# A change to a kernel

A Trainium2 kernel in Tile. Each change is traced through the code before it is run; then its result is given, and at the end why.

## The inputs

The reference program's inputs, by name, type and shape:

~~~text
x: float32 [64, 128, 256]
ctx_1024: float32 [64, 128, 256]
mask_BxS2_ik0: int32 [64, 128]
g_xattn: float32 [1]
g_ffn: float32 [1]
L0_xattn_Wq: float32 [256, 256]
L0_xattn_bq: float32 [256]
L0_xattn_Wk: float32 [256, 256]
L0_xattn_bk: float32 [256]
L0_xattn_Wv: float32 [256, 256]
L0_xattn_bv: float32 [256]
L0_ffn_Wg: float32 [8, 256]
L0_ffn_W1: float32 [8, 512, 256]
L0_ffn_W2: float32 [8, 256, 512]
L0_ffn_W3: float32 [8, 512, 256]
~~~

## The kernel

This version passes the check below. Parts that the changes do not touch are left out, as marked.

~~~python
import math
from contextlib import ExitStack
import concourse.bass as bass
import concourse.tile as tile
from concourse import bass_isa, mybir
from concourse._compat import with_exitstack
from concourse.masks import make_identity
# ... lines 8 to 13 stand in the diff
AX = mybir.AxisListType
PSUM = bass.MemoryType.PSUM
DRAM = bass.MemoryType.DRAM
P = 128
B, S, D = 64, 128, 256
N = B * S
H, DH = 16, 16
E, HID = 8, 512
CAP = N // E
GB = 4
NG = B // GB
GT = GB * S
ROW = D + E
EPS = 1e-5
SCALE = 1.0 / math.sqrt(10.0)
FAR = 16384.0
@with_exitstack
def gated_xattn_moe_kernel(
    ctx: ExitStack,
    tc: tile.TileContext,
    x: bass.AP,
    ctxT: bass.AP,
    mask: bass.AP,
    g_xattn: bass.AP,
    g_ffn: bass.AP,
    wq: bass.AP,
    bq: bass.AP,
    wk: bass.AP,
    bk: bass.AP,
    wv: bass.AP,
    bv: bass.AP,
    wg: bass.AP,
    w1: bass.AP,
    w2: bass.AP,
    w3: bass.AP,
    consts: bass.AP,
    out: bass.AP,
):
    nc = tc.nc
# ... lines 53 to 80 stand in the diff
    nc.vector.memset(ones_bf, 1.0)
    before = cp.tile([P, P], F32, name="before")
    nc.gpsimd.memset(before, 1.0)
    nc.gpsimd.affine_select(
        out=before, in_=before, compare_op=ALU.is_gt, fill=0.0, base=0,
        pattern=[[1, P]], channel_multiplier=-1,
    )
    before_bf = cp.tile([P, P], BF16, name="before_bf")
# ... lines 89 to 96 stand in the diff
        w1_sb = wp.tile([P, 2, HID], F32, name="w1_sb", tag="w1")
        w3_sb = wp.tile([P, 2, HID], F32, name="w3_sb", tag="w3")
        w2_sb = wp.tile([P, HID // P, D], F32, name="w2_sb", tag="w2")
        nc.sync.dma_start(out=w1_sb, in_=w1[e])
        nc.sync.dma_start(out=w3_sb, in_=w3[e])
        nc.sync.dma_start(out=w2_sb, in_=w2[e])
        wts[e] = (w1_sb, w3_sb, w2_sb)
    def split_expert(e):
        pairs = []
        for i, t in enumerate(wts.pop(e)):
            h = wp.tile(list(t.shape), F32R, name=f"wh{i}", tag=f"wh{i}")
            l = wp.tile(list(t.shape), F32R, name=f"wl{i}", tag=f"wl{i}")
            for c in range(2):
                cs = slice(c * t.shape[1] // 2, (c + 1) * t.shape[1] // 2)
                nc.scalar.copy(h[:, cs], t[:, cs])
# ... lines 112 to 306 stand in the diff
    lo = cp.tile([P, E, B], BF16, name="lo")
    hi = cp.tile([P, E, B], BF16, name="hi")
    it8 = cp.tile([P, E], BF16, name="it8")
    it128w = cp.tile([P, P, 16], BF16, name="it128w")
    tile0 = cp.tile([P, B], BF16, name="tile0")
    part = cp.tile([P, 1], F32, name="part")
    with tc.tile_pool(name="sel", bufs=1) as sl, tc.tile_pool(
        name="sel2", bufs=2
    ) as sl2, tc.tile_pool(name="ps_sel", bufs=1, space=PSUM) as ps_sel, tc.tile_pool(
        name="ps_cnt", bufs=2, space=PSUM
    ) as ps_cnt:
        nc.gpsimd.iota(it8, pattern=[[1, E]], base=0, channel_multiplier=0,
                       allow_small_or_imprecise_dtypes=True)
        nc.gpsimd.iota(it128w, pattern=[[1, P], [0, 16]], base=0, channel_multiplier=0,
                       allow_small_or_imprecise_dtypes=True)
        nc.gpsimd.iota(tile0, pattern=[[P, B]], base=0, channel_multiplier=0,
                       allow_small_or_imprecise_dtypes=True)
        nc.gpsimd.iota(part, pattern=[[0, 1]], base=0, channel_multiplier=1,
                       allow_small_or_imprecise_dtypes=True)
        carry = sl.tile([P, E, B], F32, name="carry")
        nc.gpsimd.memset(carry, 1.0)
        nc.gpsimd.memset(carry[:, :, 0:1], 0.0)
        def wide(t):
            return t.unsqueeze(2).to_broadcast([P, E, B])
        top = sl.tile([P, E], F32, name="top")
        nc.vector.tensor_reduce(top, scores, AX.X, ALU.max)
        gtop = sl.tile([P, E], F32, name="gtop")
        nc.gpsimd.partition_all_reduce(gtop, top, P, bass_isa.ReduceOp.max)
        ex = sl.tile([P, E, B], F32, name="ex")
        nc.vector.tensor_tensor(ex, scores, wide(gtop), ALU.subtract)
        nc.scalar.activation(ex, ex, AF.Exp)
        exT = sl.tile([P, B, E], F32, name="exT")
        nc.scalar.copy(exT, ex.rearrange("p e t -> p t e"))
        nc.sync.dma_start(
            out=table[:, D:ROW].rearrange("(t p) e -> p t e", p=P), in_=exT
        )
        def reached(thr):
            cmp = sl2.tile([P, E, B], F32, name="cmp", tag="cmp")
            nc.vector.tensor_tensor(cmp, scores, wide(thr), ALU.is_ge)
            own = sl2.tile([P, E], F32, name="own", tag="own")
            nc.vector.tensor_reduce(own, cmp, AX.X, ALU.add)
            cnt = ps_cnt.tile([P, E], F32, name="cnt", tag="cnt")
            nc.tensor.matmul(cnt, ones, own, start=True, stop=True)
            return cnt
        zero = sl.tile([P, E], F32, name="zero")
        nc.vector.memset(zero, 0.0)
        cnt = reached(zero)
        thr = sl.tile([P, E], I32, name="thr")
        nc.vector.tensor_scalar(thr, cnt, CAP - 0.5, -1.0, ALU.is_lt, ALU.mult)
        for bit in range(30, -1, -1):
            cand = sl2.tile([P, E], I32, name="cand", tag="cand")
            nc.vector.tensor_scalar(cand, thr, 1 << bit, None, ALU.bitwise_xor)
            cnt = reached(cand.bitcast(F32))
            flip = sl2.tile([P, E], I32, name="flip", tag="flip")
            nc.vector.tensor_scalar(
                flip, cnt, CAP - 0.5, float(1 << bit), ALU.is_ge, ALU.mult
# ... lines 363 to 365 left out
        above = sl.tile([P, E, B], BF16, name="above")
        nc.vector.tensor_tensor(above, scores, wide(thr_f), ALU.is_gt)
        on = sl.tile([P, E, B], BF16, name="on")
        nc.vector.tensor_tensor(on, scores, wide(thr_f), ALU.is_equal)
        def ranks(sel, name):
            flat = sel.rearrange("p e t -> p (e t)")
            own = ps_sel.tile([P, E * B], F32, name=f"own_{name}")
            nc.tensor.matmul(own, before_bf, flat, start=True, stop=True)
            tot = ps_sel.tile([P, E * B], F32, name=f"tot_{name}")
            nc.tensor.matmul(tot, ones_bf, flat, start=True, stop=True)
            inc = sl.tile([P, E, B], F32, name=f"inc_{name}")
            incf = inc.rearrange("p e t -> p (e t)")
            nc.vector.tensor_tensor_scan(
                incf, carry.rearrange("p e t -> p (e t)"), tot, 0.0, ALU.mult, ALU.add
            )
            rank = sl.tile([P, E, B], F32, name=f"rank_{name}")
            rankf = rank.rearrange("p e t -> p (e t)")
            nc.vector.tensor_tensor(rankf, incf, tot, ALU.subtract)
            nc.vector.tensor_tensor(rankf, rankf, own, ALU.add)
# ... lines 385 to 388 left out
        nc.vector.tensor_copy(n_above, inc_a[:, :, B - 1])
        nc.vector.tensor_tensor(rank_o, rank_o, wide(n_above), ALU.add)
        def flat(t):
            return t.rearrange("p e t -> p (e t)")
        pos = sl.tile([P, E, B], F32, name="pos")
        nc.vector.scalar_tensor_tensor(
            flat(rank_a), flat(rank_a), FAR, flat(above), ALU.subtract, ALU.mult
        )
        nc.vector.scalar_tensor_tensor(
            flat(rank_o), flat(rank_o), FAR, flat(on), ALU.subtract, ALU.mult
        )
        nc.vector.scalar_tensor_tensor(
            flat(pos), flat(rank_a), FAR, flat(rank_o), ALU.add, ALU.add
        )
        exs = sl.tile([P, E, B], F32, name="exs")
        nc.vector.scalar_tensor_tensor(
            flat(exs), flat(pos), CAP - 0.5, flat(ex), ALU.is_lt, ALU.mult
        )
        zown = sl.tile([P, E], F32, name="zown")
        nc.vector.tensor_reduce(zown, exs, AX.X, ALU.add)
        z = ps_cnt.tile([P, E], F32, name="z", tag="cnt")
        nc.tensor.matmul(z, ones, zown, start=True, stop=True)
        nc.vector.reciprocal(tg_over_z, z)
        nc.vector.tensor_scalar(tg_over_z, tg_over_z, tg[:, 1:2], None, ALU.mult)
        pos_i = sl.tile([P, E, B], I32, name="pos_i")
        nc.vector.tensor_copy(pos_i, pos)
        hi_i = sl.tile([P, E, B], I32, name="hi_i")
        nc.vector.tensor_scalar(hi_i, pos_i, 7, None, ALU.logical_shift_right)
        lo_i = sl.tile([P, E, B], I32, name="lo_i")
# ... lines 418 to 420 left out
    NT = CAP // P
    HT = NT // 2
    NH = HID // P
    HW = HT * P
    with tc.tile_pool(name="idx", bufs=2) as ip, tc.tile_pool(
        name="hot", bufs=2
    ) as op, tc.tile_pool(name="rows", bufs=2 * NT) as rp, tc.tile_pool(
        name="ffn", bufs=2
    ) as fp, tc.tile_pool(name="ybuf", bufs=4) as yp, tc.tile_pool(
        name="ps_idx", bufs=1, space=PSUM
    ) as ps_idx, tc.tile_pool(name="ps_x", bufs=1, space=PSUM) as ps_x, tc.tile_pool(
        name="ps_h", bufs=2, space=PSUM
    ) as ps_h, tc.tile_pool(name="ps_y", bufs=2, space=PSUM) as ps_y:
        def gather(e):
            hot_hi = op.tile([P, B, NT], BF16, name="hot_hi", tag="hot_hi")
            nc.vector.tensor_tensor(
                hot_hi,
                hi[:, e, :].unsqueeze(2).to_broadcast([P, B, NT]),
                it8.unsqueeze(1).to_broadcast([P, B, NT]),
                ALU.is_equal,
            )
            val = op.tile([P, B, 2, NT], BF16, name="val", tag="val")
            nc.vector.tensor_tensor(
                val[:, :, 0, :], hot_hi,
                tile0.unsqueeze(2).to_broadcast([P, B, NT]), ALU.mult,
            )
            nc.vector.tensor_scalar(val[:, :, 1, :], hot_hi, part, None, ALU.mult)
            ps = ps_idx.tile([P, 2 * NT], F32, name="ps_i", tag="idx")
            LB = 16
            for q in range(B // LB):
                hot = op.tile([P, P, LB], BF16, name="hot_lo", tag="hot_lo")
                nc.vector.tensor_tensor(
                    hot,
                    lo[:, e, LB * q : LB * (q + 1)].unsqueeze(1).to_broadcast([P, P, LB]),
                    it128w[:, :, :LB],
                    ALU.is_equal,
                )
                for t in range(LB):
                    b = LB * q + t
                    nc.tensor.matmul(
                        ps, hot[:, :, t], val[:, b].rearrange("p a h -> p (a h)"),
                        start=(b == 0), stop=(b == B - 1),
                    )
            both = ip.tile([P, 2 * NT], F32, name="both", tag="both")
            nc.vector.tensor_copy(both, ps)
            idx = ip.tile([P, NT], I32, name="idx", tag="idx")
            nc.vector.tensor_tensor(idx, both[:, :NT], both[:, NT:], ALU.add)
            rows = []
            for t in range(NT):
                row = rp.tile([P, ROW], F32, name="row", tag="row")
                nc.gpsimd.indirect_dma_start(
                    out=row, out_offset=None, in_=table,
                    in_offset=bass.IndirectOffsetOnAxis(ap=idx[:, t : t + 1], axis=0),
                )
                rows.append(row)
            return idx, rows
        def turn(rows, half):
            mine = rows[half * HT : (half + 1) * HT]
            xh = fp.tile([P, 2, HW], F32R, name="xh", tag="xh")
            xl = fp.tile([P, 2, HW], F32R, name="xl", tag="xl")
            for c in range(2):
                ps = ps_x.tile([P, HW], F32, name="ps_xt", tag="xt")
                for t in range(HT):
                    nc.tensor.transpose(
                        ps[:, t * P : (t + 1) * P], mine[t][:, c * P : (c + 1) * P], ident
                    )
                nc.scalar.copy(xh[:, c, :], ps)
                nc.vector.tensor_tensor(xl[:, c, :], ps, xh[:, c, :].bitcast(F32), ALU.subtract)
            return xh, xl
        def up(w, x2):
# ... lines 491 to 494 left out
            for k in range(NH):
                ks = slice(k * P, (k + 1) * P)
                p1 = ps_h.tile([P, HW], F32, name="p1", tag="p1")
                p3 = ps_h.tile([P, HW], F32, name="p3", tag="p3")
                for ps, wh, wl in ((p1, w1h, w1l), (p3, w3h, w3l)):
                    n = 0
                    for a, b in ((wh, xh), (wl, xh), (wh, xl)):
                        for c in range(2):
                            nc.tensor.matmul(
                                ps, a[:, c, ks], b[:, c, :], start=(n == 0), stop=(n == 5)
# ... lines 505 to 508 left out
                hf = fp.tile([P, HW], F32, name="hf", tag="hf")
                nc.vector.tensor_tensor(hf, act, p3, ALU.mult)
                nc.scalar.copy(hh[:, k, :], hf)
                nc.vector.tensor_tensor(hl[:, k, :], hf, hh[:, k, :].bitcast(F32), ALU.subtract)
            return hh, hl
        def down(e, half, idx, rows, w, h2):
            w2h, w2l = w[2]
            hh, hl = h2
            for t in range(HT):
                n = half * HT + t
                py = ps_y.tile([P, D], F32, name="py", tag="py")
                i = 0
                for a, b in ((hh, w2h), (hl, w2h), (hh, w2l)):
                    for k in range(NH):
                        nc.tensor.matmul(
                            py, a[:, k, t * P : (t + 1) * P], b[:, k, :],
                            start=(i == 0), stop=(i == 3 * NH - 1),
                        )
                        i += 1
                y = yp.tile([P, D], F32, name="y", tag="y")
                nc.vector.tensor_scalar(
                    y, py, rows[n][:, D + e : D + e + 1], tg_over_z[:, e : e + 1],
                    ALU.mult, ALU.mult,
                )
                nc.gpsimd.indirect_dma_start(
                    out=out,
                    out_offset=bass.IndirectOffsetOnAxis(ap=idx[:, n : n + 1], axis=0),
                    in_=y, in_offset=None, compute_op=ALU.add,
                )
        ready = gather(0)
        w = split_expert(0)
        pend = None
        for e in range(E):
            idx, rows = ready
            for half in range(2):
                x2 = turn(rows, half)
                h2 = up(w, x2)
                if half == 0 and e + 1 < E:
                    load_expert(e + 1)
                    ready = gather(e + 1)
                    wn = split_expert(e + 1)
                if pend is not None:
                    down(*pend)
                pend = (e, half, idx, rows, w, h2)
            if e + 1 < E:
# ... lines 554 to 568 stand in the diff
    import concourse.bacc as bacc
    from concourse.bass_utils import run_bass_kernel_spmd
    v = {k: np.asarray(a) for k, a in inputs.items()}
    def halves(a):
        return a.reshape(*a.shape[:-2], a.shape[-2] // P, P, a.shape[-1]).swapaxes(-3, -2)
    ctx = v["ctx_1024"].reshape(NG, GB, S, 2, P).transpose(0, 4, 3, 1, 2).reshape(NG, P, 2, GT)
    given = {
        "x": v["x"].reshape(N, D),
        "ctxT": ctx,
        "mask": v["mask_BxS2_ik0"].reshape(1, N),
# ... lines 579 to 587 stand in the diff
        "w1": halves(v["L0_ffn_W1"].swapaxes(1, 2)),
        "w2": halves(v["L0_ffn_W2"].swapaxes(1, 2)),
        "w3": halves(v["L0_ffn_W3"].swapaxes(1, 2)),
        "consts": _consts(np, ml_dtypes),
    }
    nc = bacc.Bacc("TRN2", target_bir_lowering=False, num_devices=1)
    arrays, args = {}, []
    for name, a in given.items():
        a = np.ascontiguousarray(a)
        arrays[f"in_{name}"] = a
        args.append(
            nc.dram_tensor(
                f"in_{name}", a.shape, mybir.dt.from_np(a.dtype), kind="ExternalInput"
            ).ap()
        )
    args.append(nc.dram_tensor("out_0", (N, D), F32, kind="ExternalOutput").ap())
    with tile.TileContext(nc) as tc:
        gated_xattn_moe_kernel(tc, *args)
    r = run_bass_kernel_spmd(nc, [arrays], core_ids=[0])
    return np.asarray(r.results[0]["out_0"]).reshape(B, S, D)
~~~

## The check

Each version is built for the chip and then run in the instruction-level simulator with its race detector on. The run must end, and the outputs must be finite and agree with the reference within bounds. A version can fail by a data race, a semaphore race, a deadlock, NaN or inf, wrong values, a read of memory that it has not written, or a refusal by the build. The simulator fills memory that was never written with NaN and refuses most reads of bytes that still belong to an earlier tile. Tile gives a tile its slot at its first write; tiles of one tag take their slots in the order in which the code first writes them, while other ready work may be reordered; a deadlock over slots is found when the kernel is built.

## Change 1, to the kernel above

~~~diff
--- before.py
+++ after.py
@@ -8,6 +8,7 @@
 F32 = mybir.dt.float32
 F32R = mybir.dt.float32r
 BF16 = mybir.dt.bfloat16
+F16 = mybir.dt.float16
 I32 = mybir.dt.int32
 AF = mybir.ActivationFunctionType
 ALU = mybir.AluOpType
@@ -53,28 +54,9 @@
     cp = ctx.enter_context(tc.tile_pool(name="const", bufs=1))
     dram = ctx.enter_context(tc.tile_pool(name="dram", bufs=1, space=DRAM))
     table = dram.tile([N, ROW], F32, name="table")
-    cst = cp.tile([P, 3], F32, name="cst")
-    nc.sync.dma_start(out=cst, in_=consts)
-    wq_sb = cp.tile([P, 2, D], F32, name="wq_sb")
-    wk_sb = cp.tile([P, 2, D], F32, name="wk_sb")
-    wv_sb = cp.tile([P, 2, D], F32, name="wv_sb")
-    for t, src in ((wq_sb, wq), (wk_sb, wk), (wv_sb, wv)):
-        nc.scalar.dma_start(out=t, in_=src.rearrange("(c p) d -> p c d", p=P))
-    wg_sb = cp.tile([P, 2, E], F32, name="wg_sb")
-    nc.scalar.dma_start(out=wg_sb, in_=wg)
-    bq_sb = cp.tile([P, 2], F32, name="bq_sb")
-    nc.scalar.dma_start(out=bq_sb, in_=bq)
-    bk_sb = cp.tile([P, 2], F32, name="bk_sb")
-    nc.scalar.dma_start(out=bk_sb, in_=bk)
-    bv_sb = cp.tile([P, D], F32, name="bv_sb")
-    nc.scalar.dma_start(out=bv_sb, in_=bv.to_broadcast([P, D]))
-    gates = cp.tile([P, 2], F32, name="gates")
-    nc.scalar.dma_start(out=gates[:, 0:1], in_=g_xattn.to_broadcast([P, 1]))
-    nc.scalar.dma_start(out=gates[:, 1:2], in_=g_ffn.to_broadcast([P, 1]))
-    tg = cp.tile([P, 2], F32, name="tg")
-    nc.scalar.activation(tg, gates, AF.Tanh)
     ident = cp.tile([P, P], F32, name="ident")
     make_identity(nc, ident)
+    tg = cp.tile([P, 2], F32, name="tg")
     ones = cp.tile([P, P], F32, name="ones")
     nc.vector.memset(ones, 1.0)
     ones_bf = cp.tile([P, P], BF16, name="ones_bf")
@@ -89,8 +71,6 @@
     nc.vector.tensor_copy(before_bf, before)
     neg_half = cp.tile([P, GB], F32, name="neg_half")
     nc.vector.memset(neg_half, -0.5)
-    bqs = cp.tile([P, 2], F32, name="bqs")
-    nc.vector.tensor_scalar(bqs, bq_sb, SCALE, None, ALU.mult)
     scores = cp.tile([P, E, B], F32, name="scores")
     wts = {}
     def load_expert(e):
@@ -112,195 +92,435 @@
                 nc.gpsimd.tensor_tensor(l[:, cs], t[:, cs], h[:, cs].bitcast(F32), ALU.subtract)
             pairs.append((h, l))
         return pairs
-    with tc.tile_pool(name="load", bufs=3) as lp, tc.tile_pool(
-        name="proj", bufs=2
-    ) as pp, tc.tile_pool(name="small", bufs=4) as sp, tc.tile_pool(
-        name="head", bufs=3
-    ) as hp, tc.tile_pool(name="ps_sc", bufs=2, space=PSUM) as ps_sc, tc.tile_pool(
-        name="ps_pt", bufs=2, space=PSUM
-    ) as ps_pt, tc.tile_pool(name="ps_mm", bufs=2, space=PSUM) as ps_mm:
-        def layernorm(dst, src):
+    with ExitStack() as ph1:
+        def pool(name, bufs, **kw):
+            return ph1.enter_context(tc.tile_pool(name=name, bufs=bufs, **kw))
+        c1 = pool("const1", 1)
+        st0 = pool("stage", 1)
+        xp = pool("xload", 3)
+        lp = pool("load", 2)
+        kp = pool("stack", 4)
+        qp1 = pool("parts", 1)
+        ap1 = pool("projA", 1)
+        vp = pool("vals", 3)
+        pp = pool("post", 2)
+        sp = pool("small", 4)
+        hp = pool("head", 3)
+        ps_mm = pool("ps_mm", 2, space=PSUM)
+        ps_s = pool("ps_s", 2, space=PSUM)
+        ps_t = pool("ps_t", 2, space=PSUM)
+        ps_o = pool("ps_o", 2, space=PSUM)
+        cst = c1.tile([P, 4], F32, name="cst")
+        nc.sync.dma_start(out=cst, in_=consts)
+        gates = c1.tile([P, 2], F32, name="gates")
+        nc.sync.dma_start(out=gates[:, 0:1], in_=g_xattn.to_broadcast([P, 1]))
+        nc.sync.dma_start(out=gates[:, 1:2], in_=g_ffn.to_broadcast([P, 1]))
+        x_ld, c_ld = {}, {}
+        def load_group(g):
+            x_g = xp.tile([P, GB, D], F32, name="x_g", tag="x_g")
+            nc.sync.dma_start(
+                out=x_g, in_=x[g * GT : (g + 1) * GT, :].rearrange("(t p) d -> p t d", p=P)
+            )
+            c_g = lp.tile([P, 2, GT], F32, name="c_g", tag="c_g")
+            nc.sync.dma_start(out=c_g, in_=ctxT[g])
+            x_ld[g], c_ld[g] = x_g, c_g
+        load_group(0)
+        raw = {}
+        for nm, src in (("k", wk), ("q", wq), ("v", wv)):
+            t = st0.tile([P, 2, D], F32, name=f"w{nm}_raw")
+            nc.sync.dma_start(out=t, in_=src.rearrange("(c p) d -> p c d", p=P))
+            raw[nm] = t
+        braw = st0.tile([3, 3, D], F32, name="braw")
+        for i, src in enumerate((bq, bk, bv)):
+            nc.sync.dma_start(out=braw[:, i, :], in_=src.to_broadcast([3, D]))
+        mi = st0.tile([B, S], I32, name="mi")
+        nc.sync.dma_start(out=mi, in_=mask.rearrange("o (b s) -> (o b) s", s=S))
+        mr = st0.tile([3 * NG, GT], I32, name="mr")
+        for i in range(3):
+            nc.sync.dma_start(
+                out=mr[i * NG : (i + 1) * NG], in_=mask.rearrange("o (g k) -> (o g) k", k=GT)
+            )
+        wg_sb = c1.tile([P, 2, E], F32, name="wg_sb")
+        nc.sync.dma_start(out=wg_sb, in_=wg)
+        nc.scalar.activation(tg, gates, AF.Tanh)
+        neg_id = c1.tile([P, P], BF16, name="neg_id")
+        nc.vector.tensor_scalar(neg_id, ident, -1.0, None, ALU.mult)
+        id_bf = c1.tile([P, P], BF16, name="id_bf")
+        nc.vector.tensor_copy(id_bf, ident)
+        ones_w = c1.tile([3, GT], BF16, name="ones_w")
+        nc.vector.memset(ones_w, 1.0)
+        wq_s = c1.tile([P, 2, D], F32, name="wq_s")
+        nc.vector.tensor_scalar(
+            wq_s.rearrange("p c (d h) -> p c d h", h=H),
+            raw["q"].rearrange("p c (h d) -> p c d h", h=H), SCALE, None, ALU.mult,
+        )
+        wk_f = st0.tile([P, 2, D], F32, name="wk_f")
+        nc.vector.tensor_copy(
+            wk_f.rearrange("p c (d h) -> p c d h", h=H),
+            raw["k"].rearrange("p c (h d) -> p c d h", h=H),
+        )
+        wv_f = st0.tile([P, 2, D], F32, name="wv_f")
+        nc.vector.tensor_scalar(wv_f, raw["v"], tg[:, 0:1], None, ALU.mult)
+        def two(t, nm):
+            h = c1.tile([P, 2, D], F32R, name=f"{nm}_h")
+            l = c1.tile([P, 2, D], F32R, name=f"{nm}_l")
+            nc.vector.tensor_copy(h, t)
+            nc.vector.tensor_tensor(l, t, h.bitcast(F32), ALU.subtract)
+            return h, l
+        wk_2 = two(wk_f, "wk")
+        wv_2 = two(wv_f, "wv")
+        bf = st0.tile([3, 3, D], F32, name="bf")
+        for i in range(2):
+            src = braw[:, i, :].rearrange("p (h d) -> p d h", h=H)
+            dst = bf[:, i, :].rearrange("p (d h) -> p d h", h=H)
+            nc.vector.tensor_scalar(dst, src, SCALE if i == 0 else 1.0, None, ALU.mult)
+        nc.vector.tensor_scalar(bf[:, 2, :], braw[:, 2, :], tg[0:3, 0:1], None, ALU.mult)
+        b_parts = c1.tile([3, 3, D], BF16, name="b_parts")
+        bp = [st0.tile([3, 3, D], BF16, name=f"bp{i}") for i in range(3)]
+        rest = st0.tile([3, 3, D], F32, name="rest")
+        nc.vector.tensor_copy(bp[0], bf)
+        nc.vector.tensor_tensor(rest, bf, bp[0], ALU.subtract)
+        nc.vector.tensor_copy(bp[1], rest)
+        nc.vector.tensor_tensor(bp[2], rest, bp[1], ALU.subtract)
+        nc.vector.tensor_scalar(b_parts, bp[0], cst[0:3, 1:2], None, ALU.mult)
+        for i in (1, 2):
+            pick = st0.tile([3, 3, D], BF16, name=f"pick{i}")
+            nc.vector.tensor_scalar(pick, bp[i], cst[0:3, 1 + i : 2 + i], None, ALU.mult)
+            nc.vector.tensor_tensor(b_parts, b_parts, pick, ALU.add)
+        mf = st0.tile([B, S], F32, name="mf")
+        nc.vector.tensor_scalar(mf, mi, 0.0, None, ALU.not_equal)
+        some = st0.tile([B, 1], F32, name="some")
+        nc.vector.tensor_reduce(some, mf, AX.X, ALU.max)
+        some_w = st0.tile([B, P], F32, name="some_w")
+        nc.vector.tensor_copy(some_w, some.to_broadcast([B, P]))
+        live_ps = ps_mm.tile([P, GT], F32, name="live_ps", tag="mm")
+        nc.tensor.matmul(live_ps[:, :B], some_w, ident[:B, :B], start=True, stop=True)
+        live = c1.tile([P, B], F32, name="live")
+        nc.vector.tensor_copy(live, live_ps[:, :B])
+        live_bf = c1.tile([3, B], BF16, name="live_bf")
+        nc.vector.tensor_copy(live_bf, live[0:3, :])
+        mb = st0.tile([3 * NG, GT], BF16, name="mb")
+        nc.vector.tensor_scalar(mb, mr, 0.0, cst[: 3 * NG, 0:1], ALU.is_equal, ALU.mult)
+        mb_d = dram.tile([3, N], BF16, name="mb_d")
+        nc.sync.dma_start(out=mb_d.rearrange("t (g k) -> (t g) k", k=GT), in_=mb)
+        HT2 = 2 * P
+        NR, MR, XR = 96, 99, 102
+        for i in range(4):
+            for nm in ("qst", "kst"):
+                t = kp.tile([P, H, HT2], BF16, name=nm, tag=nm)
+                nc.gpsimd.memset(t[NR:], 1.0)
+        def layernorm(dst, src, keep=None):
             st = sp.tile([P, GB, 6], F32, name="st", tag="st")
             mv = sp.tile([P, GB, 2], F32, name="mv", tag="mv")
             for j in range(GB):
                 nc.vector.bn_stats(st[:, j, :], src[:, j, :])
                 nc.vector.bn_aggr(mv[:, j, :], st[:, j, :])
+            nm = sp.tile([P, GB], F32, name="nm", tag="nm")
+            nc.gpsimd.tensor_scalar(nm, mv[:, :, 0], -1.0, None, ALU.mult)
             ve = sp.tile([P, GB], F32, name="ve", tag="ve")
-            nc.vector.tensor_scalar(ve, mv[:, :, 1], EPS, None, ALU.add)
+            nc.gpsimd.tensor_scalar(ve, mv[:, :, 1], EPS, None, ALU.add)
             rstd = sp.tile([P, GB], F32, name="rstd", tag="rstd")
             nc.gpsimd.tensor_tensor(rstd, ve, neg_half, ALU.pow)
+            if keep is not None:
+                nc.gpsimd.tensor_tensor(rstd, rstd, keep, ALU.mult)
             for j in range(GB):
-                nc.vector.tensor_scalar(
-                    dst[:, j, :], src[:, j, :], mv[:, j, 0:1], rstd[:, j : j + 1],
-                    ALU.subtract, ALU.mult,
-                )
-        def transpose_rows(dst, src):
-            for c in range(2):
-                ps = ps_mm.tile([P, GT], F32, name="ps_t", tag="mm")
-                for j in range(GB):
-                    nc.tensor.transpose(
-                        ps[:, j * P : (j + 1) * P], src[:, j, c * P : (c + 1) * P], ident
-                    )
-                if c == 0:
-                    nc.scalar.copy(dst[:, c, :], ps)
-                else:
-                    nc.vector.tensor_copy(dst[:, c, :], ps)
-        def load_group(g):
-            x_g = lp.tile([P, GB, D], F32, name="x_g", tag="x_g")
-            nc.sync.dma_start(
-                out=x_g, in_=x[g * GT : (g + 1) * GT, :].rearrange("(t p) d -> p t d", p=P)
-            )
-            c_g = lp.tile([P, 2, GT], F32, name="c_g", tag="c_g")
-            nc.sync.dma_start(out=c_g, in_=ctxT[g])
-            m_g = lp.tile([P, GT], I32, name="m_g", tag="m_g")
-            nc.sync.dma_start(
-                out=m_g, in_=mask[:, g * GT : (g + 1) * GT].to_broadcast([P, GT])
-            )
-            return x_g, c_g, m_g
-        def project(x_g, c_g, m_g):
-            keep = pp.tile([P, 2, GT], F32, name="keep", tag="keep")
-            for par in range(2):
-                nc.vector.tensor_scalar(
-                    keep[:, par, :], m_g, 0.0, cst[:, par : par + 1], ALU.not_equal, ALU.mult
-                )
-            mb = pp.tile([P, GT], BF16, name="mb", tag="mb")
-            nc.vector.tensor_scalar(mb, m_g, 0.0, cst[:, 2:3], ALU.is_equal, ALU.mult)
-            xn = pp.tile([P, GB, D], F32, name="xn", tag="xn")
-            layernorm(xn, x_g)
-            xnT = pp.tile([P, 2, GT], F32, name="xnT", tag="xnT")
-            transpose_rows(xnT, xn)
-            qT = pp.tile([P, 2, GT], F32, name="qT", tag="qT")
-            kT = pp.tile([P, 2, 2, GT], F32, name="kT", tag="kT")
-            for c in range(2):
-                pk = ps_mm.tile([P, GT], F32, name="pk", tag="mm")
+                nc.gpsimd.tensor_scalar(
+                    dst[:, j, :], src[:, j, :], nm[:, j : j + 1], rstd[:, j : j + 1],
+                    ALU.add, ALU.mult,
+                )
+        def transpose_rows(dst, src, c):
+            ps = ps_mm.tile([P, GT], F32, name="ps_tr", tag="mm")
+            for j in range(GB):
+                nc.tensor.transpose(
+                    ps[:, j * P : (j + 1) * P], src[:, j, c * P : (c + 1) * P], ident
+                )
+            nc.scalar.copy(dst[:, c, :], ps)
+        def three(ps, outs):
+            for t in range(3):
+                nc.scalar.copy(outs[t], ps)
+                if t < 2:
+                    nc.tensor.matmul(
+                        ps, neg_id, outs[t], start=False, stop=True, skip_group_check=True
+                    )
+        vals, halves_q, halves_k, x1s = {}, {}, {}, {}
+        def stage_a(g):
+            box = {}
+            def norm():
+                if g + 1 < NG:
+                    load_group(g + 1)
+                xn = ap1.tile([P, GB, D], F32, name="xn", tag="xn")
+                layernorm(xn, x_ld[g], live[:, g * GB : (g + 1) * GB])
+                box["xn"] = xn
+                ch = ap1.tile([P, 2, GT], F32R, name="ch", tag="ch")
+                cl = ap1.tile([P, 2, GT], F32R, name="cl", tag="cl")
+                c_g = c_ld.pop(g)
+                for c in range(2):
+                    nc.vector.tensor_copy(ch[:, c], c_g[:, c])
+                    nc.gpsimd.tensor_tensor(
+                        cl[:, c], c_g[:, c], ch[:, c].bitcast(F32), ALU.subtract
+                    )
+                box["c"] = ch, cl
+                box["xnT"] = ap1.tile([P, 2, GT], F32, name="xnT", tag="xnT")
+                box["q"] = qp1.tile([P, 3, 2, GT], BF16, name="q_parts", tag="q_parts")
+                box["k"] = qp1.tile([P, 3, 2, GT], BF16, name="k_parts", tag="k_parts")
+                box["qd"] = dram.tile([3, DH, H, GT], BF16, name=f"qd{g}")
+                box["kd"] = dram.tile([3, DH, H, GT], BF16, name=f"kd{g}")
+                va = vp.tile([P, GB, H, 50], BF16, name="va", tag="va")
+                nc.gpsimd.memset(va[:, :, :, 48:49], 1.0)
+                vals[g] = va
+            def turn(c):
+                transpose_rows(box["xnT"], box["xn"], c)
+            def query(c):
+                ps = ps_mm.tile([P, GT], F32, name="pq", tag="mm")
+                cs = slice(c * P, (c + 1) * P)
+                nc.tensor.matmul(
+                    ps, b_parts[:, 0, cs],
+                    live_bf[:, g * GB : (g + 1) * GB].unsqueeze(2).to_broadcast([3, GB, P]),
+                    start=True, stop=False,
+                )
                 for cc in range(2):
                     nc.tensor.matmul(
-                        pk, wk_sb[:, cc, c * P : (c + 1) * P], c_g[:, cc, :],
-                        start=(cc == 0), stop=(cc == 1),
-                    )
-                for par in range(2):
-                    nc.vector.scalar_tensor_tensor(
-                        kT[:, c, par, :], pk, bk_sb[:, c : c + 1], keep[:, par, :],
-                        ALU.add, ALU.mult,
-                    )
-            for c in range(2):
-                pq = ps_mm.tile([P, GT], F32, name="pq", tag="mm")
-                for cc in range(2):
+                        ps, wq_s[:, cc, cs], box["xnT"][:, cc, :], start=False, stop=(cc == 1)
+                    )
+                three(ps, [box["q"][:, t, c, :] for t in range(3)])
+            def key(c):
+                ps = ps_mm.tile([P, GT], F32, name="pk", tag="mm")
+                cs = slice(c * P, (c + 1) * P)
+                ch, cl = box["c"]
+                nc.tensor.matmul(ps, b_parts[:, 1, cs], ones_w, start=True, stop=False)
+                n = 0
+                for w, a in ((wk_2[0], ch), (wk_2[1], ch), (wk_2[0], cl)):
+                    for cc in range(2):
+                        nc.tensor.matmul(
+                            ps, w[:, cc, cs], a[:, cc, :], start=False, stop=(n == 5)
+                        )
+                        n += 1
+                three(ps, [box["k"][:, t, c, :] for t in range(3)])
+            def value(jj):
+                ps = ps_mm.tile([P, 2, D], F32, name="pv", tag="mm")
+                ch, cl = box["c"]
+                for i in range(2):
+                    tok = slice((2 * jj + i) * P, (2 * jj + i + 1) * P)
                     nc.tensor.matmul(
-                        pq, wq_sb[:, cc, c * P : (c + 1) * P], xnT[:, cc, :],
-                        start=(cc == 0), stop=(cc == 1),
-                    )
-                nc.scalar.activation(
-                    qT[:, c, :], pq, AF.Identity, bias=bqs[:, c : c + 1], scale=SCALE
-                )
-            return qT, kT, mb
-        def attend(j, x_g, c_g, qT, kT, mb, x1_g):
-            tok = slice(j * P, (j + 1) * P)
-            pv_ps = ps_mm.tile([P, GT], F32, name="pv", tag="mm")
-            for cc in range(2):
-                nc.tensor.matmul(
-                    pv_ps[:, :D], c_g[:, cc, tok], wv_sb[:, cc, :],
-                    start=(cc == 0), stop=(cc == 1),
-                )
-            va = hp.tile([P, H, DH + 1], F32, name="va", tag="va")
-            nc.gpsimd.memset(va[:, :, DH : DH + 1], 1.0)
-            nc.vector.tensor_tensor(
-                va[:, :, :DH],
-                pv_ps[:, :D].rearrange("p (h d) -> p h d", d=DH),
-                bv_sb.rearrange("p (h d) -> p h d", d=DH),
-                ALU.add,
+                        ps[:, i], ones_w[:, :P], b_parts[:, 2, :], start=True, stop=False
+                    )
+                    n = 0
+                    for a, w in ((ch, wv_2[0]), (cl, wv_2[0]), (ch, wv_2[1])):
+                        for cc in range(2):
+                            nc.tensor.matmul(
+                                ps[:, i], a[:, cc, tok], w[:, cc, :], start=False, stop=(n == 5)
+                            )
+                            n += 1
+                va = vals[g]
+                v4 = ps.rearrange("p j (h d) -> p j h d", d=DH)
+                for t in range(3):
+                    out_t = va[:, 2 * jj : 2 * jj + 2, :, t * DH : (t + 1) * DH]
+                    nc.scalar.copy(out_t, v4)
+                    if t < 2:
+                        for i in range(2):
+                            nc.tensor.matmul(
+                                v4[:, i], neg_id, out_t[:, i], start=False, stop=True,
+                                skip_group_check=True,
+                            )
+            def put(nm):
+                for t in range(3):
+                    nc.sync.dma_start(
+                        out=box[nm + "d"][t].rearrange("(c d) h k -> (d h) c k", c=2),
+                        in_=box[nm][:, t],
+                    )
+            return [
+                norm, lambda: key(0), lambda: key(1), lambda: put("k"),
+                lambda: turn(0), lambda: turn(1), lambda: query(0), lambda: query(1),
+                lambda: put("q"), lambda: value(0), lambda: value(1),
+            ], box
+        def stacks(hf, box):
+            g = hf // 2
+            tok = slice((hf % 2) * HT2, (hf % 2 + 1) * HT2)
+            q = kp.tile([P, H, HT2], BF16, name="qst", tag="qst")
+            k = kp.tile([P, H, HT2], BF16, name="kst", tag="kst")
+            r = 0
+            for n in (3, 2, 1):
+                nc.sync.dma_start(
+                    out=k[r : r + DH * n], in_=box["kd"][0:n, :, :, tok],
+                )
+                nc.sync.dma_start(
+                    out=q[r : r + DH * n],
+                    in_=box["qd"][3 - n, :, :, tok].unsqueeze(0).to_broadcast([n, DH, H, HT2]),
+                )
+                r += DH * n
+            nc.sync.dma_start(
+                out=k[NR:MR],
+                in_=mb_d[:, hf * HT2 : (hf + 1) * HT2].unsqueeze(1).to_broadcast([3, H, HT2]),
             )
-            po = None
-            for pair in range(2):
-                sc = ps_sc.tile([P, 2, 4, P], F32, name="sc", tag="sc")
-                for ii in range(2):
-                    i = 2 * pair + ii
-                    r = slice(32 * i, 32 * i + 32)
+            halves_q[hf], halves_k[hf] = q, k
+        mx_of = {}
+        def stage_s(b):
+            hf, i2 = b // 2, b % 2
+            tok = slice(i2 * P, (i2 + 1) * P)
+            def bank(i):
+                if i2 == 0 and i == 0:
+                    mx_of[hf] = sp.tile([P, 2, H], F32, name="mx", tag="mx")
+                q, k = halves_q[hf], halves_k[hf]
+                sc = ps_s.tile([P, 4, P], F32, name="sc", tag="sc")
+                for m in range(4):
+                    h = 4 * i + m
                     nc.tensor.matmul(
-                        sc[:, ii],
-                        ones_bf[r, :],
-                        mb[r, tok].unsqueeze(1).to_broadcast([32, 4, P]),
-                        start=True, stop=False,
-                    )
-                for c in range(2):
-                    for ii in range(2):
-                        i = 2 * pair + ii
-                        r = slice(32 * i, 32 * i + 32)
+                        sc[:, m, :], q[:MR, h, tok], k[:MR, h, tok], start=True, stop=True
+                    )
+                nc.vector.tensor_reduce(
+                    mx_of[hf][:, i2, 4 * i : 4 * i + 4], sc, AX.X, ALU.max
+                )
+            def finish():
+                mx = mx_of.pop(hf)
+                nm = sp.tile([P, 2, 3, H], BF16, name="nmx", tag="nmx")
+                neg = sp.tile([P, 2, H], F32, name="neg", tag="neg")
+                nc.gpsimd.tensor_scalar(neg, mx, -1.0, None, ALU.mult)
+                nc.gpsimd.tensor_scalar(nm[:, :, 0, :], mx, -1.0, None, ALU.mult)
+                nc.gpsimd.tensor_tensor(neg, neg, nm[:, :, 0, :], ALU.subtract)
+                nc.gpsimd.tensor_scalar(nm[:, :, 1, :], neg, 1.0, None, ALU.mult)
+                nc.gpsimd.tensor_tensor(nm[:, :, 2, :], neg, nm[:, :, 1, :], ALU.subtract)
+                mt = ps_mm.tile([3 * H, 2, P], BF16, name="mt", tag="mm")
+                for i in range(2):
+                    nc.tensor.transpose(
+                        mt[:, i, :], nm[:, i].rearrange("p t h -> p (t h)"), id_bf
+                    )
+                ms = sp.tile([3 * H, 2, P], BF16, name="ms", tag="ms")
+                nc.scalar.copy(ms, mt)
+                nc.sync.dma_start(out=halves_q[hf][MR:XR], in_=ms)
+            ps = [lambda i=i: bank(i) for i in range(4)]
+            if i2 == 1:
+                ps.append(finish)
+            return ps
+        def stage_p(b):
+            g, j = b // GB, b % GB
+            hf, i2 = b // 2, b % 2
+            tok = slice(i2 * P, (i2 + 1) * P)
+            box = {}
+            def score(i):
+                if i == 0 and j == 0:
+                    x1s[g] = pp.tile([P, GB, D], F32, name="x1_g", tag="x1_g")
+                q, k = halves_q[hf], halves_k[hf]
+                st = ps_t.tile([P, 4, P], F32, name="sct", tag="sct")
+                for m in range(4):
+                    h = 4 * i + m
+                    nc.tensor.matmul(
+                        st[:, m, :], k[:XR, h, tok], q[:XR, h, tok], start=True, stop=True
+                    )
+                pf = hp.tile([P, 4, P], F32, name="pf", tag="pf")
+                nc.scalar.activation(pf, st, AF.Exp)
+                phi = hp.tile([P, 4, P], F16, name="phi", tag="phi")
+                nc.scalar.activation(phi, st, AF.Exp)
+                plo = hp.tile([P, 4, P], F16, name="plo", tag="plo")
+                eng = nc.gpsimd if i % 2 else nc.vector
+                eng.tensor_tensor(plo, pf, phi, ALU.subtract)
+                box[i] = phi, plo
+            def weigh(i):
+                if i % 2 == 0:
+                    box["po"] = ps_o.tile([P, 8, 50], F32, name="po", tag="po")
+                if i == 0:
+                    box["at"] = hp.tile([P, H, DH], F32, name="at", tag="at")
+                po = box["po"]
+                phi, plo = box.pop(i)
+                for m in range(4):
+                    h = 4 * i + m
+                    o = po[:, h % 8, 0:49]
+                    v = vals[g][:, j, h, 0:49]
+                    nc.tensor.matmul(o, phi[:, m, :], v, start=True, stop=False)
+                    nc.tensor.matmul(o, plo[:, m, :], v, start=False, stop=True)
+                if i % 2 == 1:
+                    hs = slice(4 * i - 4, 4 * i + 4)
+                    rden = sp.tile([P, 8], F32, name="rden", tag="rden")
+                    nc.vector.reciprocal(rden, po[:, :, 48])
+                    rs = sp.tile([P, 8, DH], F32, name="rs", tag="rs")
+                    nc.vector.tensor_reduce(
+                        rs, po[:, :, 0:48].rearrange("p h (t d) -> p h d t", t=3), AX.X, ALU.add
+                    )
+                    nc.vector.tensor_tensor(
+                        box["at"][:, hs, :], rs,
+                        rden.unsqueeze(2).to_broadcast([P, 8, DH]), ALU.mult,
+                    )
+                if i == 3:
+                    nc.gpsimd.tensor_tensor(
+                        x1s[g][:, j, :], box["at"].rearrange("p h d -> p (h d)"),
+                        x_ld[g][:, j, :], ALU.add,
+                    )
+            return score, weigh
+        def stage_r(g):
+            box = {}
+            def norm():
+                x_ld.pop(g)
+                x1_g = x1s.pop(g)
+                rows = slice(g * GT, (g + 1) * GT)
+                nc.sync.dma_start(
+                    out=out[rows, :].rearrange("(t p) d -> p t d", p=P), in_=x1_g
+                )
+                xn2 = pp.tile([P, GB, D], F32, name="xn2", tag="xn2")
+                layernorm(xn2, x1_g)
+                nc.sync.dma_start(
+                    out=table[rows, 0:D].rearrange("(t p) d -> p t d", p=P), in_=xn2
+                )
+                box["xn2"] = xn2
+                box["xn2T"] = pp.tile([P, 2, GT], F32, name="xn2T", tag="xn2T")
+            def route():
+                xn2T = box["xn2T"]
+                ps = ps_mm.tile([P, GT], F32, name="ps_rt", tag="mm")
+                for j in range(GB):
+                    for cc in range(2):
                         nc.tensor.matmul(
-                            sc[:, ii, 2 * c : 2 * c + 2, :], qT[r, c, tok], kT[r, c, :, tok],
-                            start=False, stop=(c == 1),
+                            ps[:, j * E : (j + 1) * E],
+                            xn2T[:, cc, j * P : (j + 1) * P], wg_sb[:, cc, :],
+                            start=(cc == 0), stop=(cc == 1),
                         )
-                scf = sc.rearrange("p i m k -> p (i m) k")
-                top = sp.tile([P, 8], F32, name="top", tag="top")
-                nc.vector.tensor_reduce(top, scf, AX.X, ALU.max)
-                pr = hp.tile([P, 8, P], F32, name="pr", tag="pr")
-                nc.vector.tensor_tensor(
-                    pr, scf, top.unsqueeze(2).to_broadcast([P, 8, P]), ALU.subtract
-                )
-                nc.scalar.activation(pr, pr, AF.Exp)
-                if po is None:
-                    po = ps_mm.tile([P, GT], F32, name="po", tag="mm")
-                for ii in range(2):
-                    i = 2 * pair + ii
-                    pt = ps_pt.tile([P, 4, P], F32, name="pt", tag="pt")
-                    for m in range(4):
-                        nc.tensor.transpose(pt[:, m, :], pr[:, 4 * ii + m, :], ident)
-                    ptS = hp.tile([P, 4, P], F32, name="ptS", tag="ptS")
-                    nc.scalar.copy(ptS, pt)
-                    for m in range(4):
-                        h = 8 * (m // 2) + 2 * i + m % 2
-                        nc.tensor.matmul(
-                            po[:, h * (DH + 1) : (h + 1) * (DH + 1)],
-                            ptS[:, m, :], va[:, h, :],
-                            start=True, stop=True,
-                        )
-            pov = po[:, : H * (DH + 1)].rearrange("p (h d) -> p h d", d=DH + 1)
-            rden = sp.tile([P, H], F32, name="rden", tag="rden")
-            nc.vector.reciprocal(rden, pov[:, :, DH])
-            nc.vector.tensor_scalar(rden, rden, tg[:, 0:1], None, ALU.mult)
-            x1v = x1_g[:, j, :].rearrange("p (h d) -> p h d", d=DH)
-            nc.vector.tensor_tensor(
-                x1v, pov[:, :, :DH], rden.unsqueeze(2).to_broadcast([P, H, DH]), ALU.mult
-            )
-            nc.vector.tensor_tensor(x1_g[:, j, :], x1_g[:, j, :], x_g[:, j, :], ALU.add)
-        def route(g, x1_g):
-            rows = slice(g * GT, (g + 1) * GT)
-            nc.sync.dma_start(
-                out=out[rows, :].rearrange("(t p) d -> p t d", p=P), in_=x1_g
-            )
-            xn2 = pp.tile([P, GB, D], F32, name="xn2", tag="xn2")
-            layernorm(xn2, x1_g)
-            nc.sync.dma_start(
-                out=table[rows, 0:D].rearrange("(t p) d -> p t d", p=P), in_=xn2
-            )
-            xn2T = pp.tile([P, 2, GT], F32, name="xn2T", tag="xn2T")
-            transpose_rows(xn2T, xn2)
-            ps = ps_mm.tile([P, GT], F32, name="ps_s", tag="mm")
-            for j in range(GB):
-                for cc in range(2):
-                    nc.tensor.matmul(
-                        ps[:, j * E : (j + 1) * E],
-                        xn2T[:, cc, j * P : (j + 1) * P], wg_sb[:, cc, :],
-                        start=(cc == 0), stop=(cc == 1),
-                    )
-            nc.vector.tensor_copy(
-                scores[:, :, g * GB : (g + 1) * GB],
-                ps[:, : GB * E].rearrange("p (t e) -> p e t", e=E),
-            )
-        loaded = {0: load_group(0)}
-        pending = None
-        for g in range(NG):
-            if g + 1 < NG:
-                loaded[g + 1] = load_group(g + 1)
-            x_g, c_g, m_g = loaded.pop(g)
-            qT, kT, mb = project(x_g, c_g, m_g)
-            x1_g = lp.tile([P, GB, D], F32, name="x1_g", tag="x1_g")
-            for j in range(GB):
-                attend(j, x_g, c_g, qT, kT, mb, x1_g)
-                if j == 0 and pending is not None:
-                    route(*pending)
-            pending = (g, x1_g)
-        route(*pending)
+                nc.vector.tensor_copy(
+                    scores[:, :, g * GB : (g + 1) * GB],
+                    ps[:, : GB * E].rearrange("p (t e) -> p e t", e=E),
+                )
+            return [
+                norm, lambda: transpose_rows(box["xn2T"], box["xn2"], 0),
+                lambda: transpose_rows(box["xn2T"], box["xn2"], 1), route,
+            ]
+        AHEAD_A, AHEAD_S = 9, 3
+        a_queue, box_of = [], {}
+        late = None
+        r_queue = []
+        for b in range(-AHEAD_A, B + 6):
+            ab = b + AHEAD_A
+            if ab % GB == 0 and ab // GB < NG:
+                pieces, bx = stage_a(ab // GB)
+                box_of[ab // GB] = bx
+                a_queue += pieces
+            todo = []
+            sb = b + AHEAD_S
+            need = b + AHEAD_S + 2
+            pre = []
+            if need % 2 == 0 and 0 <= need < B:
+                pre.append(lambda hf=need // 2: stacks(hf, box_of[hf // 2]))
+            s_pieces = stage_s(sb) if 0 <= sb < B else []
+            p_now = stage_p(b) if 0 <= b < B else None
+            if b >= GB and b % GB == 0 and b // GB - 1 < NG:
+                r_queue += stage_r(b // GB - 1)
+            na = -(-len(a_queue) // (GB - ab % GB))
+            a_now, a_queue = a_queue[:na], a_queue[na:]
+            r_now, r_queue = r_queue[:1], r_queue[1:]
+            fill = a_now + r_now
+            for f in pre:
+                f()
+            for i in range(4):
+                if p_now:
+                    p_now[0](i)
+                if s_pieces:
+                    s_pieces.pop(0)()
+                if late is not None:
+                    late()
+                    late = None
+                n = -(-len(fill) // (4 - i))
+                for f in fill[:n]:
+                    f()
+                fill = fill[n:]
+                if p_now:
+                    late = lambda w=p_now[1], i=i: w(i)
+            for f in s_pieces:
+                f()
     wp = ctx.enter_context(tc.tile_pool(name="ffn_w", bufs=2))
     load_expert(0)
     tg_over_z = cp.tile([P, E], F32, name="tg_over_z")
@@ -554,15 +774,14 @@
                 w = wn
         down(*pend)
 def _consts(np, ml_dtypes):
-    p = np.arange(P)
-    even = (p // DH) % 2 == 0
     a = np.float32(-1e9).astype(ml_dtypes.bfloat16).astype(np.float32)
     b = np.float32(-1e9 - float(a)).astype(ml_dtypes.bfloat16).astype(np.float32)
     c = np.float32(-1e9 - float(a) - float(b))
     assert float(c) == float(c.astype(ml_dtypes.bfloat16))
-    parts = np.zeros(32, np.float32)
-    parts[:3] = a, b, c
-    return np.stack([even, ~even, np.tile(parts, 4)], axis=1).astype(np.float32)
+    out = np.zeros((P, 4), np.float32)
+    out[: 3 * NG, 0] = np.repeat([a, b, c], NG)
+    out[:3, 1:4] = np.eye(3)
+    return out
 def kernel(**inputs):
     import ml_dtypes
     import numpy as np
@@ -579,9 +798,9 @@
         "g_xattn": v["g_xattn"].reshape(1, 1),
         "g_ffn": v["g_ffn"].reshape(1, 1),
         "wq": v["L0_xattn_Wq"],
-        "bq": v["L0_xattn_bq"].reshape(2, P).T,
+        "bq": v["L0_xattn_bq"].reshape(1, D),
         "wk": v["L0_xattn_Wk"],
-        "bk": v["L0_xattn_bk"].reshape(2, P).T,
+        "bk": v["L0_xattn_bk"].reshape(1, D),
         "wv": v["L0_xattn_Wv"],
         "bv": v["L0_xattn_bv"].reshape(1, D),
         "wg": halves(v["L0_ffn_Wg"].T),
~~~

### Trace

1. The diff, hunk by hunk.
- Header: `F16` is added.
- Setup: weight, bias and gate loads leave `cp`; `tg` is declared without its activation; `bqs` goes.
- Phase one: an `ExitStack` of eleven SBUF pools and four PSUM pools replaces seven pools. There are new DRAM tiles `mb_d`, `qd{g}` and `kd{g}`, and stacked operands `qst` and `kst`, four buffers each. Work is pipelined as stages A, S, P and R.
- `_consts`: returns [128, 4] instead of [128, 3].
- Host: `bq` and `bk` become [1, 256].

2. `F16` is used for `phi` and `plo` only. `tg` is written by `nc.scalar.activation(tg, gates, AF.Tanh)` before `wv_f` reads it. `bqs` has no reader left in the printed lines. These close at once.

3. `_consts`: `out[: 3 * NG, 0]` fills 48 rows, and NG = 64/4 = 16. The mask copy `mr` is [48, 512], row i*16+g. `mb` multiplies by `cst[:48, 0:1]`, so rows 0-15 take a, 16-31 b, 32-47 c. `mb_d.rearrange("t (g k) -> (t g) k", k=GT)` has the same order. The layout agrees, and `eye(3)` in columns 1 to 3 serves `cst[0:3, 1 + i : 2 + i]` for i = 1, 2.

4. PSUM: `ps_mm`, `ps_s`, `ps_t` and `ps_o` have two buffers each. `sc` and `sct` are 4*128*4 = 2048 bytes, `po` is 8*50*4 = 1600, and `mm` is 2048. Eight banks are held out of eight, all inside `ph1`. It fits exactly.

5. SBUF: does phase one fit? The stack tiles alone are large, so the total is formed. Each distinct name in a one-buffer pool is taken as its own slot. That is how the passing `ranks` must work, since `rank_a` and `rank_o` live together in a pool with `bufs=1`. Bytes per partition:
- `const1`: `wq_s` 2048, `wk_h`/`wk_l` 4096, `wv_h`/`wv_l` 4096, `b_parts` 1536, `ones_w` 1024, `neg_id` and `id_bf` 512, `live` 256, `live_bf` 128, `wg_sb` 64, `cst` and `gates` 24. Total 13784.
- `stage`: three raw weights 6144, `braw` 3072, `mi` 512, `mr` 2048, `wk_f` 2048, `wv_f` 2048, `bf` 3072, `bp0..2` 4608, `rest` 3072, two picks 3072, `mf` 512, `some` 4, `some_w` 512, `mb` 1024. Total 31748.
- `xload`: 3 * 4096 = 12288. `load`: 2 * 4096 = 8192.
- `stack`: `[P, H, HT2]` in bf16 is 16*256*2 = 8192; two tags, four buffers: 65536.
- `parts`: 3*2*512*2 = 6144, two tags: 12288.
- `projA`: `xn`, `ch`, `cl`, `xnT` at 4096: 16384.
- `vals`: 4*16*50*2 = 6400, three buffers: 19200.
- `post`: `x1_g`, `xn2`, `xn2T` at 4096, two buffers: 24576.
- `small`: 96+32+16+16+16+128+192+128+512+32+512 = 1680, four buffers: 6720.
- `head`: `pf` 2048, `phi` 1024, `plo` 1024, `at` 1024, three buffers: 15360.
The eleven pools sum to 226076 bytes.

6. `cp` is open throughout. Its tiles visible before the pools are `ident` 512, `ones` 512, `ones_bf` 256, `before` 512, `before_bf` 256, `scores` 2048, and `neg_half` and `tg` 24: 4120. Later tiles of the same pool add `lo` 1024, `hi` 1024, `it128w` 4096, `tile0` 128, `it8` 16, `part` 4 and `tg_over_z` 32: 6324. The whole is 236520 bytes, about 231 KiB, before padding.

7. What is the limit? The Trainium skill's page on SBUF gives 224 KiB active per partition, 229376 bytes, and about 208 KiB, 212992 bytes, after the descriptor scratch. The total passes the usable figure by about 23,600 bytes. Even without the late tiles of `cp`, 230196 bytes exceed about 208 KiB by about 17,300, and exceed the full 229376 as well.

8. Can any of these pools share space in time? All are entered by `ph1.enter_context(tc.tile_pool(...))` in one `ExitStack`, which closes only after the loop over b. `stage` is used only in setup, but nothing closes it earlier. Its 31748 bytes stay beside `stack`, `post` and `head`. Were `stage` reclaimed, 204772 bytes would fit, but no printed line does this. `wp` opens after the block and does not add to the sum. The overflow stands.

9. If space were found, what of the stacks? Setup runs `nc.gpsimd.memset(t[NR:], 1.0)` on four `qst` and four `kst` tiles, filling partitions 96 to 127. Then `stacks(0, ...)` makes a fifth `q` and `k` on the same tags, reusing slot 0. It writes `q[0:48]`, `q[48:80]`, `q[80:96]`, the same rows of `k`, and `k[96:99]`. `stage_s(0)` then reads `q[:MR, h, tok]`, partitions 0 to 98. Rows 96 to 98 of this `q` have no writer under this tile; the ones there belong to the earlier tile. The check refuses such a read. Later `k[:XR]` reads rows 99 to 101, likewise left by the earlier tile. This is a second fault, on every schedule, met only once the simulator runs.

10. Partition starts and operands: `memset` starts at 96 with 32 rows, legal. `q[MR:XR]` and `k[NR:MR]` are written by DMA, not by an engine. GpSimd touches only SBUF in `layernorm`, `finish` and the `x1s` add. The transpose `mt` is bf16 like its input `nm`, which suits the rule that transposes write the input dtype. The `three` residual matmuls add on columns already written in that bank, because `start=False` keeps the bits.

11. Pipeline order: at b = -9 group 0's stage A begins (ab = 0). Eleven pieces go 3, 3, 3, 2 over b = -9..-6, so `put("k")` and `put("q")` are issued by b = -7. `stacks(0)` runs where need = b+5 = 0, b = -5, after both. The middle and last groups keep that offset. The pool `xload` holds groups g, g+1 and up to g+2 in three slots. A new `x_g` is loaded after its oldest reader is queued only if stage P of that group is near its end. At ab = 4 group 2 takes the third slot; at ab = 8 group 3 needs group 0's slot while b = -1, before `stage_p(0)` is issued. That `x_g` waits on stage P's reads of group 0, and `sync` holds the loads ahead of `stacks`. For b = 0 the stacks were issued at b = -5, but those for b = 2 come at b = -3, and for b = 4 at b = -1. At b = -1 `pre` runs first, and at b = 1 the stack DMAs for half 3 sit behind the waiting load; group 0 needs only halves 0 and 1, so no cycle appears here.

12. Weighing: the allocation failure is met when the kernel is built, before any simulated read, and is certain on every schedule if the pools are reserved as their scopes show. The stale rows of `qst` and `kst` come second. The forecast is that the build refuses the version for want of SBUF space, with the stale-tile read as the alternative if the space were found.

Verdict before the run: the build refuses it (chance of passing: 5 in 100).

### Result

The version was refused by the build.

~~~text
ValueError: Not enough space for pool "post" with 24 kb per partition, max_allocated=0 in MemoryType.SB. There was 22.28125 kb per partition left
  Pool allocated at kernel.py:97
  line 824, in kernel: gated_xattn_moe_kernel(tc, *args)
~~~

## Trying a fix

Steps 5 to 8 found the overflow: `post` asks for 24 kb, its 24576 bytes, and 22.28125 kb are left, with `small` and `head` still to come. Closing `stage` before `stack` opens recovers 31748 bytes. Step 9's unwritten rows are mended too, by reusing the four initialised pairs.

~~~diff
--- before.py
+++ after.py
@@ -97,18 +97,12 @@
             return ph1.enter_context(tc.tile_pool(name=name, bufs=bufs, **kw))
         c1 = pool("const1", 1)
-        st0 = pool("stage", 1)
         xp = pool("xload", 3)
         lp = pool("load", 2)
-        kp = pool("stack", 4)
-        qp1 = pool("parts", 1)
-        ap1 = pool("projA", 1)
-        vp = pool("vals", 3)
-        pp = pool("post", 2)
-        sp = pool("small", 4)
-        hp = pool("head", 3)
         ps_mm = pool("ps_mm", 2, space=PSUM)
         ps_s = pool("ps_s", 2, space=PSUM)
         ps_t = pool("ps_t", 2, space=PSUM)
         ps_o = pool("ps_o", 2, space=PSUM)
+        setup = ph1.enter_context(ExitStack())
+        st0 = setup.enter_context(tc.tile_pool(name="stage", bufs=1))
         cst = c1.tile([P, 4], F32, name="cst")
         nc.sync.dma_start(out=cst, in_=consts)
@@ -204,10 +198,20 @@
         mb_d = dram.tile([3, N], BF16, name="mb_d")
         nc.sync.dma_start(out=mb_d.rearrange("t (g k) -> (t g) k", k=GT), in_=mb)
+        setup.close()
+        kp = pool("stack", 4)
+        qp1 = pool("parts", 1)
+        ap1 = pool("projA", 1)
+        vp = pool("vals", 3)
+        pp = pool("post", 2)
+        sp = pool("small", 4)
+        hp = pool("head", 3)
         HT2 = 2 * P
         NR, MR, XR = 96, 99, 102
+        ring = {"qst": [], "kst": []}
         for i in range(4):
             for nm in ("qst", "kst"):
                 t = kp.tile([P, H, HT2], BF16, name=nm, tag=nm)
                 nc.gpsimd.memset(t[NR:], 1.0)
+                ring[nm].append(t)
         def layernorm(dst, src, keep=None):
             st = sp.tile([P, GB, 6], F32, name="st", tag="st")
@@ -337,6 +341,6 @@
             g = hf // 2
             tok = slice((hf % 2) * HT2, (hf % 2 + 1) * HT2)
-            q = kp.tile([P, H, HT2], BF16, name="qst", tag="qst")
-            k = kp.tile([P, H, HT2], BF16, name="kst", tag="kst")
+            q = ring["qst"][hf % 4]
+            k = ring["kst"][hf % 4]
             r = 0
             for n in (3, 2, 1):
~~~

Without `stage` the later peak is 204772 bytes before padding, below 212992. Each pair keeps its ones in rows 96 to 101 where no DMA replaces them. `stacks(hf)` is issued at b = 2hf - 5, after the last scores of half hf - 4 at b = 2hf - 7, so reuse orders correctly. The risks are the wait of the third following `x_g` for its slot and DMA shapes that no earlier run has tried; they leave moderate confidence. Chance of passing: 66 in 100.

The patched version gave wrong values.

~~~text
output 0 (64, 128, 256): relative error 1.652e-01 (under 2e-2 is asked for); farthest at (0, 2, 43): -19.94912338256836 for -8.388254165649414
~~~

### A second try, on top of the first

The run shows the first try's faults gone; wrong values that they hid now appear. In `value`, `ps` is one 2048-byte bank holding two halves. The bias matmul of i = 1 has `start=True`, and, as the Trainium skill's page on PSUM says, that clears the written bits of the whole bank, half 0 included. The first `neg_id` matmul on `v4[:, 0]` then overwrites instead of adding. With hi the first copy, the second part becomes -hi, the next matmul adds hi, and the third is 0. The parts sum to 0, so even batches lose their attention output; (0, 2, 43) lies in batch 0. Change 1 wrote these matmuls. A repair can clear once, before both halves. One bias matmul over both does so, as `key` does. No other printed bank resumes accumulation after another group's start.

~~~diff
--- before.py
+++ after.py
@@ -304,14 +304,16 @@
                 ps = ps_mm.tile([P, 2, D], F32, name="pv", tag="mm")
                 ch, cl = box["c"]
+                nc.tensor.matmul(
+                    ps, ones_w[:, :P], b_parts[:, 2, :].unsqueeze(1).to_broadcast([3, 2, D]),
+                    start=True, stop=False,
+                )
                 for i in range(2):
                     tok = slice((2 * jj + i) * P, (2 * jj + i + 1) * P)
-                    nc.tensor.matmul(
-                        ps[:, i], ones_w[:, :P], b_parts[:, 2, :], start=True, stop=False
-                    )
                     n = 0
                     for a, w in ((ch, wv_2[0]), (cl, wv_2[0]), (ch, wv_2[1])):
                         for cc in range(2):
                             nc.tensor.matmul(
-                                ps[:, i], a[:, cc, tok], w[:, cc, :], start=False, stop=(n == 5)
+                                ps[:, i], a[:, cc, tok], w[:, cc, :], start=False,
+                                stop=(i == 1 and n == 5),
                             )
                             n += 1
~~~

The single start covers 2 * 256 = 512 columns, exactly one bank, and sets the bits of both halves. The twelve products and the four residual matmuls then all add. The stop moves to the last product, as the former `sc` groups, opened whole and continued by slices, had it. No space changes. The remaining risk is another numerical fault, or a small error that changes an expert's choice of tokens; the exact match with batch 0 makes passing likely. Chance of passing: 84 in 100.

The patched version passed the check.

The passed run confirms both patches together, in the simulator and not on a chip. The second try's hunk was the only change since wrong values, so it cures that fault; closing `stage` cures the lack of space. The ring of `qst` and `kst` pairs was not run alone, so step 9's fault stays unproven. What is given up is overlap: tiles placed on `stage`'s bytes wait for its last uses. "the exact match with batch 0" overstates one farthest element.

## Why change 1 failed

The deciding rule is that pools open together must fit together. It comes from the scopes in the code and from the message; the Trainium skill's page on SBUF gives the size. Before the change, phase one held fewer SBUF pools, with fewer bytes in all, and no setup pool beside them.

The second fault has its own rule. A group's opening matmul clears the written bits of the whole bank in the quadrants that it writes, so no other group's start may reach that bank and those quadrants between a group's own start and the last matmul that adds to it. The Trainium skill's page on PSUM gives the rule. The old code put `pv` alone in its tile and never added to it after its stop.

On a chip. The build refuses this version, so no program exists and nothing reaches a chip.

The trace in hindsight. The forecast of the build's refusal was right. Steps 5 to 8 decided it: 226076 and 236520 recount correctly, and step 8's figure of 204772 without `stage` is the route that the repair takes.

Step 9's second fault is sound by the code, but no run shows it. The patched version lacks it, since each reused pair keeps its own memset rows.

Step 10 examined `three` but passed over `value`, where the residual matmuls follow a second `start=True` in the same bank. The first repaired run gave wrong values, and the patched version passed once that start was gone.

Step 11 rests partly on a guess, "`sync` holds the loads ahead of `stacks`"; Tile may reorder ready work. Its "so no cycle appears here" does not follow from that guess. The DMA of `finish` for half 1 into `halves_q[hf][MR:XR]` is also on `sync`, written at b = 0 behind group 3's load of b = -1. Stage P of b = 2 needs it before group 0's `x_g` can be released, so a queue in strict code order would close a cycle. Both repaired versions were built and ran to the end, so no such deadlock arose in them.

To carry over. When a change opens many SBUF pools in one `ExitStack`, add the bytes of every pool open together, setup-only pools included, against about 208 KiB per partition, and look for the line that closes the setup pool before the large ones open. Where a matmul adds to a PSUM tile after its stop, look for another group's `start=True` in the same bank and quadrants between the tile's own start and that addition.
